# A change to a kernel

A Trainium2 kernel in raw Bass. Each change is traced through the code before it is run; then its result is given, and at the end why.

## The inputs

The reference program's inputs, by name, type and shape:

~~~text
x: float32 [4, 512, 256]
ctx_1024: float32 [4, 64, 256]
L0_xattn_Wv: float32 [256, 256]
L0_xattn_Wk: float32 [256, 256]
L0_xattn_Wq: float32 [256, 256]
L0_xattn_Wo: float32 [256, 256]
L0_xattn_bo: float32 [256]
L0_ffn_router_w: float32 [256, 8]
L0_ffn_router_b: float32 [8]
L0_ffn_w1: float32 [8, 256, 512]
L0_ffn_b1: float32 [8, 512]
L0_ffn_w2: float32 [8, 512, 256]
L0_ffn_b2: float32 [8, 256]
L0_ffn_sw1: float32 [2, 256, 512]
L0_ffn_sb1: float32 [2, 512]
L0_ffn_sw2: float32 [2, 512, 256]
L0_ffn_sb2: float32 [2, 256]
~~~

## The kernel

This version passes the check below. Parts that the changes do not touch are left out, as marked.

~~~python
import numpy as np
import concourse.bass as bass
from concourse import mybir
from contextlib import ExitStack
F32 = mybir.dt.float32
F32R = mybir.dt.float32r
BF16 = mybir.dt.bfloat16
I32 = mybir.dt.int32
U32 = mybir.dt.uint32
ALU = mybir.AluOpType
ACT = mybir.ActivationFunctionType
AX = mybir.AxisListType
P = 128
B, S, D = 4, 512, 256
TOK = B * S
NT = TOK // P
TPB = S // P
L = 64
NH, HD = 16, 16
C = D // P
HPC = P // HD
NJ = NH // 2
# ... lines 23 to 28 stand in the diff
XG_ROWS = FILL_ROW + P
TILES = (2 * TOK + NE * (P - 1)) // P
SKIP = 2 * TOK + 4096
def attention(nc, ios, keep, scratch):
    (x, ctx, Wv, Wk, Wq, Wo, bo, rw, rb, sb2) = ios
    p12, counts, metas = keep
    x1_d, xt_d, xg_d = scratch
    with ExitStack() as es:
        def sb(name, shape, dt=F32):
            return es.enter_context(nc.sbuf_tensor(name, shape, dt))
        def sem(name):
            return es.enter_context(nc.semaphore(name))
        xres = sb("xres", [P, NT, D])
        wraw = sb("wraw", [P, 4, C, D])
        craw = sb("craw", [P, C, D])
        WT = sb("WT", [P, 4, C, D])
        ctxT = sb("ctxT", [P, C, B * L])
        ctxT2 = sb("ctxT2", [P, C, B, 2, L])
        KT = sb("KT", [P, C, B, L])
        Vsb = sb("Vsb", [P, B, D])
        Kbd = sb("Kbd", [P, 2, C, HPC, L])
        Vbd = sb("Vbd", [P, 2, NJ, P])
        maskK = sb("maskK", [P, HPC])
        maskV = sb("maskV", [P, 4, HPC])
        ident = sb("ident", [P, P])
        tri = sb("tri", [P, P], BF16)
        ones = sb("ones", [P, P], BF16)
        bo_bc = sb("bo_bc", [P, D])
        rb_bc = sb("rb_bc", [P, NE])
        sb2_bc = sb("sb2_bc", [P, NSH, D])
        sbh = sb("sbh", [P, D])
        rws = sb("rws", [P, C, NE])
        iota8 = sb("iota8", [P, NE])
        ebase = sb("ebase", [P, NE])
        ids = sb("ids", [P, 2, NT], I32)
        half = sb("half", [P, 1])
# ... lines 65 to 68 left out
        st2 = sb("st2", [P, NT, 6])
        mv2 = sb("mv2", [P, NT, 2])
        ve2 = sb("ve2", [P, NT])
# ... lines 72 to 74 left out
        QT = sb("QT", [P, 2, C, P])
# ... lines 76 to 79 left out
        PT = sb("PT", [P, 2, NJ, P])
        OT = sb("OT", [P, 2, C, P])
        x1 = sb("x1", [P, 2, D])
        x1s = sb("x1s", [P, 2, D])
        rows = sb("rows", [P, 2, 2, TPB, ROW])
        x2T = sb("x2T", [P, 2, C, P])
        gates = sb("gates", [P, TPB, NE])
# ... lines 87 to 90 left out
        ohs = sb("ohs", [P, NT, NE], BF16)
        ohc = sb("ohc", [P, TPB + 1, NE], BF16)
        gd = sb("gd", [P, TPB])
        ge = sb("ge", [P, TPB])
# ... lines 95 to 100 left out
        psS = es.enter_context(nc.psum_tensor("psS", [P, 2, C, 512], F32))
        psP = es.enter_context(nc.psum_tensor("psP", [P, NJ, P], F32))
        psA = es.enter_context(nc.psum_tensor("psA", [P, 512], F32))
        psD = es.enter_context(nc.psum_tensor("psD", [P, 512], F32))
        psW = psS[:, :, :, :].rearrange("p a c n -> p (a c) n")
        ld_w, ld_c, ld_small = sem("ld_w"), sem("ld_c"), sem("ld_small")
        ld_x = [sem(f"ld_x{b}") for b in range(B)]
# ... lines 108 to 111 left out
        kbd_ready, vbd_ready = sem("kbd_ready"), sem("vbd_ready")
        st1_done, mv1_done, ve1_done, rs1_done, xn_done = sem("st1_done"), sem("mv1_done"), sem("ve1_done"), sem("rs1_done"), sem("xn_done")
        xnt_psum, xnt_sb, qt_psum, qt_sb = sem("xnt_psum"), sem("xnt_sb"), sem("qt_psum"), sem("qt_sb")
        scores_done, max_done, shift_done, exp_done = sem("scores_done"), sem("max_done"), sem("shift_done"), sem("exp_done")
        sum_done, inv_done, probs_done = sem("sum_done"), sem("inv_done"), sem("probs_done")
        pt_psum, pt_sb, ot_psum, ot_sb = sem("pt_psum"), sem("pt_sb"), sem("ot_psum"), sem("ot_sb")
        att_psum, x1_done, x1s_done, x1_stored = sem("att_psum"), sem("x1_done"), sem("x1s_done"), [sem(f"x1_stored{i}") for i in range(2)]
        xbo_done, sbh_done, small_done = sem("xbo_done"), sem("sbh_done"), sem("small_done")
        st2_done, mv2_done, ve2_done, rs2_done, rows_done = sem("st2_done"), sem("mv2_done"), sem("ve2_done"), sem("rs2_done"), sem("rows_done")
        x2t_psum, x2t_sb, x2t_stored = sem("x2t_psum"), sem("x2t_sb"), [sem(f"x2t_stored{i}") for i in range(2)]
        gates_psum, gates_done = sem("gates_psum"), sem("gates_done")
        ids_done = sem("ids_done")
        route, gap_ready, exp2_done, ohs_ready, ranks_psum = sem("route"), sem("gap_ready"), sem("exp2_done"), sem("ohs_ready"), sem("ranks_psum")
        ranks_read, slots_ready, scattered, total_psum = sem("ranks_read"), sem("slots_ready"), [sem(f"scattered{i}") for i in range(2)], sem("total_psum")
        block = es.enter_context(nc.Block())
        @block.sync
        def _(sp):
            for m, w in enumerate((Wq, Wk, Wv, Wo)):
                sp.dma_start(wraw[:, m], w.rearrange("(c p) e -> p c e", p=P)).then_inc(ld_w, 16)
            for b in range(B):
                sp.dma_start(xres[:, b * TPB:(b + 1) * TPB], x[b].rearrange("(t p) d -> p t d", p=P)).then_inc(ld_x[b], 16)
            for g in range(NT):
                sp.wait_ge(x1s_done, g + 1)
                sp.dma_start(x1_d[g], x1s[:, g % 2]).then_inc(x1_stored[g % 2], 16)
                sp.wait_ge(x2t_sb, g + 1)
                sp.dma_start(xt_d[:, :, g * P:(g + 1) * P], x2T[:, g % 2]).then_inc(x2t_stored[g % 2], 16)
# ... lines 138 to 141 left out
        def _(pool):
# ... lines 143 to 145 left out
            pool.memset(tri[:], 1.0).then_inc(consts, 1)
            pool.memset(ones[:], 1.0).then_inc(consts, 1)
# ... lines 148 to 153 left out
            pool.affine_select(out=tri[:], in_=tri[:], compare_op=ALU.is_ge, fill=0.0, base=-1,
                               pattern=[[1, P]], channel_multiplier=-1).then_inc(consts, 1)
            pool.affine_select(out=maskK[:], in_=maskK[:], compare_op=ALU.is_ge, fill=0.0, base=0,
                               pattern=[[-HD, HPC]], channel_multiplier=1).then_inc(consts, 1)
            pool.affine_select(out=maskV[:], in_=maskV[:], compare_op=ALU.is_ge, fill=0.0, base=0,
                               pattern=[[2 * L, 4], [-L, HPC]], channel_multiplier=1).then_inc(consts, 1)
            pool.iota(iota8[:], pattern=[[1, NE]], base=0, channel_multiplier=0,
                      allow_small_or_imprecise_dtypes=True).then_inc(consts, 1)
            pool.iota(ebase[:], pattern=[[CAP, NE]], base=0, channel_multiplier=0,
                      allow_small_or_imprecise_dtypes=True).then_inc(consts, 1)
            pool.iota(ids[:, 0, :], pattern=[[P, NT]], base=0, channel_multiplier=1).then_inc(consts, 1)
            pool.iota(ids[:, 1, :], pattern=[[P, NT]], base=TOK, channel_multiplier=1).then_inc(consts, 1)
            pool.iota(filler[:, D:D + 1].bitcast(I32), pattern=[[0, 1]], base=SKIP, channel_multiplier=1).then_inc(consts, 1)
            pool.wait_ge(consts, 17)
            pool.affine_select(out=maskK[:], in_=maskK[:], compare_op=ALU.is_ge, fill=0.0, base=HD - 1,
                               pattern=[[HD, HPC]], channel_multiplier=-1).then_inc(consts, 1)
            pool.affine_select(out=maskV[:], in_=maskV[:], compare_op=ALU.is_ge, fill=0.0, base=L - 1,
                               pattern=[[-2 * L, 4], [L, HPC]], channel_multiplier=-1).then_inc(consts, 1)
            pool.dma_start(xg_d[FILL_ROW:FILL_ROW + P, :], filler[:]).then_inc(fillers, 16)
            pool.wait_ge(ld_small, 16 * 4)
            pool.tensor_tensor(out=sbh[:], in0=sb2_bc[:, 0], in1=sb2_bc[:, 1], op=ALU.add).then_inc(small_done, 1)
            pool.wait_ge(small_done, 1)
            pool.tensor_scalar(out=sbh[:], in0=sbh[:], scalar1=1.0 / NSH, scalar2=None, op0=ALU.mult).then_inc(small_done, 1)
            pool.wait_ge(small_done, 2)
            def k_diagonal(b):
                if b == 0:
                    pool.wait_ge(kv_sb, C)
                    pool.wait_ge(consts, 19)
                if b >= 2:
                    pool.wait_ge(scores_done, TPB * (b - 1))
                for c in range(C):
                    pool.tensor_tensor(out=Kbd[:, b % 2, c], in0=KT[:, c, b].unsqueeze(1).to_broadcast([P, HPC, L]),
                                       in1=maskK[:].unsqueeze(2).to_broadcast([P, HPC, L]), op=ALU.mult).then_inc(kbd_ready, 1)
            k_diagonal(0)
            def rstd1(g):
                pool.wait_ge(ve1_done, g + 1)
# ... lines 190 to 216 stand in the diff
                    pool.wait_ge(ids_done, b + 1)
                    pool.wait_ge(slots_ready, b + 1)
                    for t in range(TPB):
                        for k in range(2):
                            pool.indirect_dma_start(xg_d, bass.IndirectOffsetOnAxis(ap=slots[:, b % 2, k, t:t + 1], axis=0),
                                                    rows[:, b % 2, k, t, :], None).then_inc(scattered[b % 2], 16)
            for parity in range(2):
                pool.wait_ge(scattered[parity], 16 * NT)
            pool.wait_ge(fillers, 16)
        @block.scalar
        def _(act):
            nc.scalar.dma_start(craw[:], ctx.rearrange("(r b) k e -> (b k) r e", b=2)).then_inc(ld_c, 16)
            nc.scalar.dma_start(bo_bc[:], bo.partition_broadcast(P)).then_inc(ld_small, 16)
            nc.scalar.dma_start(rb_bc[:], rb.partition_broadcast(P)).then_inc(ld_small, 16)
            nc.scalar.dma_start(sb2_bc[:], sb2.partition_broadcast(P)).then_inc(ld_small, 16)
            nc.scalar.dma_start(rws[:], rw.rearrange("(c p) e -> p c e", p=P)).then_inc(ld_small, 16)
            for m in range(4):
                act.wait_ge(wt_psum, m + 1)
                nc.scalar.activation(WT[:, m], psW[:, m].rearrange("p (c f) -> p c f", c=C), ACT.Copy).then_inc(wt_sb, 1)
            act.wait_ge(ctxt_psum, 1)
            nc.scalar.activation(ctxT[:], psA[:, :].rearrange("p (c n) -> p c n", c=C), ACT.Copy).then_inc(ctxt_sb, 1)
            for c in range(C):
                nc.scalar.activation(ctxT2[:, c], psA[:, c * 256:(c + 1) * 256].rearrange("p (b k) -> p b k", b=B).unsqueeze(2).to_broadcast([P, B, 2, L]),
                                     ACT.Copy).then_inc(ctxt_sb, 1)
            act.wait_ge(kv_psum, 1)
            nc.scalar.activation(KT[:, 0], psP[:, 0:2].rearrange("p a (b k) -> p (a b) k", k=L), ACT.Copy, scale=float(HD) ** -0.5).then_inc(kv_sb, 1)
            nc.scalar.activation(KT[:, 1], psP[:, 4:6].rearrange("p a (b k) -> p (a b) k", k=L), ACT.Copy, scale=float(HD) ** -0.5).then_inc(kv_sb, 1)
            act.wait_ge(kv_psum, 2)
            nc.scalar.activation(Vsb[:], psW[:, :, 0:D], ACT.Copy).then_inc(kv_sb, 1)
            def xnt_evac(g):
                act.wait_ge(xnt_psum, g + 1)
                if g >= 2:
                    act.wait_ge(qt_psum, g - 1)
                nc.scalar.activation(xnT[:, g % 2], psA[:, 0:D].rearrange("p (c n) -> p c n", c=C), ACT.Copy).then_inc(xnt_sb, 1)
            def qt_evac(g):
                act.wait_ge(qt_psum, g + 1)
                if g >= 2:
                    act.wait_ge(scores_done, g - 1)
# ... lines 255 to 289 stand in the diff
            def stats(g):
                b = g // TPB
                if g % TPB == 0:
                    dve.wait_ge(ld_x[b], 16)
                nc.vector.bn_stats(st1[:, g], xres[:, g]).then_inc(st1_done, 1)
            def norm1(g):
                dve.wait_ge(rs1_done, g + 1)
                if g >= 2:
                    dve.wait_ge(xnt_psum, g - 1)
                nc.vector.tensor_scalar(out=xn[:, g % 2], in0=xres[:, g], scalar1=mv1[:, g, 0:1], scalar2=rs1[:, g:g + 1],
                                        op0=ALU.subtract, op1=ALU.mult).then_inc(xn_done, 1)
            def aggregate(g):
                dve.wait_ge(st1_done, g + 1)
# ... lines 303 to 309 stand in the diff
            norm1(0)
            norm1(1)
            def v_diagonal(b):
                if b == 0:
                    dve.wait_ge(kv_sb, C + 1)
                    dve.wait_ge(consts, 19)
                if b >= 2:
                    dve.wait_ge(ot_psum, TPB * (b - 1))
                for c in range(C):
                    nc.vector.tensor_tensor(out=Vbd[:, b % 2, 4 * c:4 * c + 4].rearrange("p j (h d) -> p j h d", d=HD),
                                            in0=Vsb[:, b, c * P:(c + 1) * P].rearrange("p (h d) -> p h d", d=HD).unsqueeze(1).to_broadcast([P, 4, HPC, HD]),
                                            in1=maskV[:].unsqueeze(3).to_broadcast([P, 4, HPC, HD]), op=ALU.mult).then_inc(vbd_ready, 1)
            v_diagonal(0)
            routed = [0]
            def chain(ins):
                routed[0] += 1
                ins.then_inc(route, 1)
                dve.wait_ge(route, routed[0])
            chain(nc.vector.memset(ohc[:, 0], 0.0))
            def choose(b):
                dve.wait_ge(gates_done, TPB * (b + 1))
                for t in range(TPB):
                    ins = nc.vector.max(out=top[:, t], in_=gates[:, t])
                chain(ins)
                for t in range(TPB):
                    ins = nc.vector.max_index(out=topi[:, t], in_max=top[:, t], in_values=gates[:, t])
                chain(ins)
                nc.vector.tensor_tensor(out=gd[:], in0=top[:, :, 1], in1=top[:, :, 0], op=ALU.subtract).then_inc(gap_ready, 1)
                chain(nc.vector.tensor_copy(topf[:].rearrange("p k t -> p t k"), topi[:, :, 0:2]))
                for k in range(2):
                    ins = nc.vector.tensor_tensor(out=oh[:, k], in0=iota8[:].unsqueeze(1).to_broadcast([P, TPB, NE]),
                                                  in1=topf[:, k].unsqueeze(2).to_broadcast([P, TPB, NE]), op=ALU.is_equal)
                chain(ins)
                chain(nc.vector.tensor_tensor(out=ohs[:, b * TPB:(b + 1) * TPB], in0=oh[:, 0], in1=oh[:, 1], op=ALU.add))
                for t in range(TPB):
                    ins = nc.vector.tensor_tensor(out=ohc[:, t + 1], in0=ohc[:, t], in1=ohs[:, b * TPB + t], op=ALU.add)
                    if t < TPB - 1:
                        chain(ins)
                ins.then_inc(ohs_ready, 1)
            def place(b):
                dve.wait_ge(ranks_psum, b + 1)
                nc.vector.tensor_tensor(out=rk[:], in0=psD[:, 384:384 + TPB * NE].rearrange("p (t e) -> p t e", e=NE),
                                        in1=ebase[:].unsqueeze(1).to_broadcast([P, TPB, NE]), op=ALU.add).then_inc(ranks_read, 1)
                dve.wait_ge(ranks_read, b + 1)
                for k in range(2):
                    ins = nc.vector.tensor_tensor(out=pk[:, k], in0=oh[:, k], in1=rk[:], op=ALU.mult)
                chain(ins)
                chain(nc.vector.reduce_sum(slotf[:], pk[:], axis=AX.X))
                if b >= 2:
                    dve.wait_ge(scattered[b % 2], 16 * 2 * TPB * (b // 2))
                nc.vector.tensor_copy(slots[:, b % 2], slotf[:]).then_inc(slots_ready, 1)
                dve.wait_ge(exp2_done, b + 1)
                chain(nc.vector.tensor_scalar(out=ge1[:], in0=ge[:], scalar1=1.0, scalar2=None, op0=ALU.add))
                chain(nc.vector.reciprocal(p12[:, 0, b * TPB:(b + 1) * TPB], ge1[:]))
# ... lines 364 to 386 stand in the diff
                        dve.wait_ge(x1s_done, g - 1)
                    nc.vector.tensor_tensor(out=x1[:, g % 2], in0=psD[:, 0:D], in1=xres[:, g], op=ALU.add).then_inc(x1_done, 1)
                if s < NT:
                    if s >= 3:
                        dve.wait_ge(pt_psum, s - 2)
# ... lines 392 to 407 stand in the diff
                        dve.wait_ge(scattered[b % 2], 16 * 2 * TPB * (b // 2))
# ... lines 409 to 431 stand in the diff
        def _(pe):
            pe.wait_ge(consts, 17)
            pe.wait_ge(ld_w, 16 * 4)
            for m in range(4):
                for c in range(C):
                    for f in range(C):
                        last = nc.tensor.transpose(psW[:, m, c * D + f * P:c * D + (f + 1) * P], wraw[:, m, f, c * P:(c + 1) * P], ident[:])
                last.then_inc(wt_psum, 1)
            pe.wait_ge(ld_c, 16)
            for c in range(C):
                for r in range(C):
                    last = nc.tensor.transpose(psA[:, c * 256 + r * P:c * 256 + (r + 1) * P], craw[:, r, c * P:(c + 1) * P], ident[:])
            last.then_inc(ctxt_psum, 1)
            pe.wait_ge(ctxt_sb, 1 + C)
            pe.wait_ge(wt_sb, 4)
            for f in range(C):
                for c in range(C):
                    last = nc.tensor.matmul(psP[:, 4 * f:4 * f + 2].rearrange("p a n -> p (a n)"), WT[:, 1, c, f * P:(f + 1) * P], ctxT[:, c],
                                            start=(c == 0), stop=(c == C - 1))
            last.then_inc(kv_psum, 1)
            for b in range(B):
                for c in range(C):
                    last = nc.tensor.matmul(psW[:, b, 0:D], ctxT2[:, c, b].rearrange("p a k -> p (a k)"), WT[:, 2, c],
                                            start=(c == 0), stop=(c == C - 1))
            last.then_inc(kv_psum, 1)
            def xn_transpose(g):
                pe.wait_ge(xn_done, g + 1)
                for c in range(C):
                    last = nc.tensor.transpose(psA[:, c * P:(c + 1) * P], xn[:, g % 2, c * P:(c + 1) * P], ident[:])
                last.then_inc(xnt_psum, 1)
            def queries(g):
                pe.wait_ge(xnt_sb, g + 1)
                for f in range(C):
                    for c in range(C):
                        last = nc.tensor.matmul(psA[:, D + f * P:D + (f + 1) * P], WT[:, 0, c, f * P:(f + 1) * P], xnT[:, g % 2, c],
                                                start=(c == 0), stop=(c == C - 1))
                last.then_inc(qt_psum, 1)
# ... lines 469 to 491 stand in the diff
                    if s % TPB == 0:
                        pe.wait_ge(kbd_ready, C * (b + 1))
                    pe.wait_ge(qt_sb, s + 1)
                    if s >= 2:
                        pe.wait_ge(shift_done, s - 1)
                    for c in range(C):
                        last = nc.tensor.matmul(psS[:, s % 2, c], QT[:, s % 2, c], Kbd[:, b % 2, c].rearrange("p h k -> p (h k)"),
                                                start=True, stop=True)
# ... lines 500 to 505 stand in the diff
                    if g >= 1:
                        pe.wait_ge(pt_sb, g)
# ... lines 508 to 553 stand in the diff
HALF = 256
NQ = TOK // HALF
def shared_experts(nc, ios, keep, scratch):
    (w1, w2, sw1, sb1, sw2) = ios
    w_hi, w_lo, counts, row_tab, exp_tab, tabs_ready = keep
    x1_d, xt_d, xg_d, acc_d = scratch
    with ExitStack() as es:
        def sb(name, shape, dt=F32):
            return es.enter_context(nc.sbuf_tensor(name, shape, dt))
        def sem(name):
            return es.enter_context(nc.semaphore(name))
        s_hi = sb("s_hi", [P, NSH, WPE], F32R)
        s_lo = sb("s_lo", [P, NSH, WPE], F32R)
        raw = sb("raw", [P, 2, WPE // 2])
        xt = sb("xt", [P, 2, C, HALF])
        xt_hi = sb("xt_hi", [P, 2, C, HALF], F32R)
        xt_lo = sb("xt_lo", [P, 2, C, HALF], F32R)
        g = sb("g", [P, 2, HALF])
        h_hi = sb("h_hi", [P, NSH, HC, HALF], F32R)
        h_lo = sb("h_lo", [P, NSH, HC, HALF], F32R)
        x1 = sb("x1b", [P, 2, D])
        acc = sb("accs", [P, 2, D])
        sb1T = sb("sb1T", [P, NSH, HC])
        filler = sb("filler2", [P, ROW])
        tile_f = sb("tile_f", [1, TILES])
        ntf = sb("ntf", [1, NE])
        nti = sb("nti", [1, 2, NE], I32)
        cum = sb("cum", [1, NE])
        onef = sb("onef", [1, NE])
        past = sb("past", [1, 2, NE, TILES])
        exp_f = sb("exp_f", [1, TILES])
        row_f = sb("row_f", [1, 3, TILES])
        fill_f = sb("fill_f", [1, 2, NE])
        fill_i = sb("fill_i", [1, NE], I32)
        psH = es.enter_context(nc.psum_tensor("psH", [P, 4, 512], F32))
        psY = es.enter_context(nc.psum_tensor("psY", [P, 4, 512], F32))
# ... lines 590 to 653 left out
        def _(act):
            nc.scalar.dma_start(sb1T[:], sb1.rearrange("s (p c) -> p s c", p=P)).then_inc(b1_in, 16)
            done = [0]
            def split(n):
                act.wait_ge(raw_in[n % 2], 16 * (n // 2 + 1))
                nc.scalar.activation(piece_target(0, n), raw[:, n % 2], ACT.Copy).then_inc(hi_done, 1)
            def x1_load(q):
                for u in range(2):
# ... lines 662 to 664 left out
                    nc.scalar.dma_start(x1[:, u], x1_d[t]).then_inc(x1_in[u], 16)
# ... lines 666 to 668 left out
            for q in range(NQ):
# ... lines 670 to 673 left out
                nc.scalar.activation(xt_hi[:, q % 2], xt[:, q % 2], ACT.Copy).then_inc(xhi_done, 1)
# ... lines 675 to 693 left out
        def _(dve):
# ... lines 695 to 701 left out
            chain(V.tensor_scalar(out=nti[:, 0], in0=counts[0:1, :], scalar1=float(P - 1), scalar2=None, op0=ALU.add))
            chain(V.tensor_scalar(out=nti[:, 1], in0=nti[:, 0], scalar1=P.bit_length() - 1, scalar2=None, op0=ALU.arith_shift_right))
            chain(V.tensor_copy(ntf[:], nti[:, 1]))
            chain(V.tensor_tensor_scan(out=cum[:], data0=onef[:], data1=ntf[:], initial=0.0, op0=ALU.mult, op1=ALU.add))
# ... lines 706 to 708 left out
            V.tensor_tensor(out=fill_f[:, 1], in0=fill_f[:, 0], in1=counts[0:1, :], op=ALU.add)
# ... lines 710 to 715 left out
            chain(V.scalar_tensor_tensor(out=row_f[:, 0], in0=row_f[:, 1], scalar=float(P), in1=row_f[:, 2], op0=ALU.mult, op1=ALU.add))
            chain(V.tensor_scalar(out=row_f[:, 1], in0=row_f[:, 0], scalar1=-1.0, scalar2=float(FILL_ROW), op0=ALU.mult, op1=ALU.add))
            chain(V.tensor_tensor(out=row_f[:, 2], in0=row_f[:, 1], in1=past[:, 0, NE - 1], op=ALU.mult))
            chain(V.tensor_tensor(out=row_f[:, 1], in0=row_f[:, 0], in1=row_f[:, 2], op=ALU.add))
            V.tensor_copy(row_tab[:], row_f[:, 1]).then_inc(tabs_ready, 1)
            V.tensor_copy(exp_tab[:], exp_f[:]).then_inc(tabs_ready, 1)
            for q in range(NQ):
# ... lines 723 to 732 left out
                for u in range(2):
# ... lines 734 to 738 left out
                    V.scalar_tensor_tensor(out=acc[:, u], in0=psY[:, (q % 2) * 2 + u, 0:D], scalar=1.0 / NSH, in1=x1[:, u],
                                           op0=ALU.mult, op1=ALU.add).then_inc(acc_done, 1)
        @block.tensor
        def _(pe):
            for q in range(NQ):
                for s in range(NSH):
# ... lines 745 to 748 left out
                    for c in range(HC):
# ... lines 750 to 753 left out
                        for ch in range(C):
                            w = slice(ch * HF + c, (ch + 1) * HF, HC)
                            for a, b in ((s_lo, xt_hi), (s_hi, xt_lo), (s_hi, xt_hi)):
                                last = nc.tensor.matmul(psH[:, n % 4, 0:HALF], a[:, s, w], b[:, q % 2, ch], start=(k == 0), stop=(k == 3 * C - 1))
                                k += 1
                        last.then_inc(h_psum, 1)
                for s in range(NSH):
# ... lines 761 to 763 left out
                    for u in range(2):
                        for c in range(HC):
                            w = slice(C * HF + c * D, C * HF + (c + 1) * D)
                            for k, (a, b) in enumerate(((h_hi, s_lo), (h_lo, s_hi), (h_hi, s_hi))):
                                last = nc.tensor.matmul(psY[:, (q % 2) * 2 + u, 0:D], a[:, s, c, u * P:(u + 1) * P], b[:, s, w],
                                                        start=(s == 0 and c == 0 and k == 0), stop=(s == NSH - 1 and c == HC - 1 and k == 2))
                    last.then_inc(y_psum, 1)
def routed_experts(nc, ios, keep, scratch, out):
# ... lines 772 to 774 left out
    with ExitStack() as es:
        def sb(name, shape, dt=F32):
            return es.enter_context(nc.sbuf_tensor(name, shape, dt))
        def sem(name):
            return es.enter_context(nc.semaphore(name))
# ... lines 780 to 782 left out
        NXB, NYB = 8, 4
# ... lines 784 to 795 left out
        ps = es.enter_context(nc.psum_tensor("ps3", [P, 8, 512], F32))
# ... lines 797 to 833 left out
        def _(act):
            nc.scalar.dma_start(b1T[:], b1.rearrange("e (p c) -> p e c", p=P)).then_inc(small, 16)
            nc.scalar.dma_start(b2_bc[:], b2.partition_broadcast(P)).then_inc(small, 16)
            for t in range(-1, TILES + 1):
                if t + 1 < TILES:
# ... lines 839 to 842 left out
                    nc.scalar.activation(x_hi[:, n % 2], ps[:, n % 2, 0:D].rearrange("p (c n) -> p c n", c=C), ACT.Copy).then_inc(xhi_done, 1)
                if 0 <= t < TILES:
# ... lines 845 to 847 left out
                    nc.scalar.activation(hpre[:, t % 2], ps[:, 2 + t % 2], ACT.Copy).then_inc(hpre_done, 1)
# ... lines 849 to 863 left out
        def _(dve):
# ... lines 865 to 867 left out
            for t in range(-1, TILES + 2):
# ... lines 869 to 873 left out
                if 1 <= t <= TILES:
# ... lines 875 to 879 left out
                    V.tensor_tensor(out=hb[:, n % 2], in0=ps[:, 4 + n % 2].rearrange("p (c n) -> p c n", c=HC),
                                    in1=b1T[:, bass.ds(e, 1), :].squeeze(1).unsqueeze(2).to_broadcast([P, HC, P]), op=ALU.add).then_inc(hb_done, 1)
# ... lines 882 to 884 left out
                if 2 <= t:
# ... lines 886 to 890 left out
                    V.tensor_tensor(out=y[:, n % NYB], in0=ps[:, 6 + n % 2, 0:D], in1=b2_bc[:, bass.ds(e, 1), :].squeeze(1),
                                    op=ALU.add).then_inc(y_done, 1)
            for t in range(NT):
                dve.wait_ge(yin_in[t % 4], 32 * (t // 4 + 1))
                V.scalar_tensor_tensor(out=ain[:, t % 4], in0=yin[:, t % 4, 0], scalar=p12[:, 0, t:t + 1], in1=ain[:, t % 4],
                                       op0=ALU.mult, op1=ALU.add).then_inc(half_done, 1)
# ... lines 897 to 899 left out
                V.scalar_tensor_tensor(out=fin[:, t % 4], in0=yin[:, t % 4, 1], scalar=p12[:, 1, t:t + 1], in1=ain[:, t % 4],
                                       op0=ALU.mult, op1=ALU.add).then_inc(fin_done, 1)
        @block.tensor
        def _(pe):
            pe.wait_ge(cst, 2)
            pe.wait_ge(tabs_ready, 2)
            def x_transpose(n):
# ... lines 907 to 909 left out
                for c in range(C):
                    last = nc.tensor.transpose(ps[:, n % 2, c * P:(c + 1) * P], xg[:, n % NXB, c * P:(c + 1) * P], ident[:])
                last.then_inc(xt_psum, 1)
            x_transpose(0)
            for t in range(TILES + 2):
                if t + 1 < TILES:
                    x_transpose(t + 1)
                if t < TILES:
# ... lines 918 to 922 left out
                    for c in range(C):
                        for a, b in ((x_hi, w_lo), (x_lo, w_hi), (x_hi, w_hi)):
                            last = nc.tensor.matmul(ps[:, 2 + t % 2], a[:, t % 2, c], b[:, bass.ds(e, 1), c * HF:(c + 1) * HF].squeeze(1),
                                                    start=(k == 0), stop=(k == 3 * C - 1))
                            k += 1
                    last.then_inc(hid_psum, 1)
                if 1 <= t <= TILES:
# ... lines 930 to 933 left out
                    for c in range(HC):
                        last = nc.tensor.transpose(ps[:, 4 + n % 2, c * P:(c + 1) * P], hpre[:, n % 2, c:HF:HC], ident[:])
                    last.then_inc(ht_psum, 1)
                if 2 <= t:
# ... lines 938 to 943 left out
                    for c in range(HC):
                        for a, b in ((h_hi, w_lo), (h_lo, w_hi), (h_hi, w_hi)):
                            last = nc.tensor.matmul(ps[:, 6 + n % 2, 0:D], a[:, n % 2, c],
# ... lines 947 to 949 left out
                    last.then_inc(res_psum, 1)
def build(nc, a, out):
# ... lines 952 to 956 left out
    with ExitStack() as es:
        def sb(name, shape, dt=F32):
            return es.enter_context(nc.sbuf_tensor(name, shape, dt))
# ... lines 960 to 976 left out
def kernel(**inputs):
# ... lines 978 to 985 left out
    out = nc.dram_tensor("out", (B, S, D), F32, kind="ExternalOutput").ap()
# ... lines 987 to 989 left out
~~~

## The check

Each version is built for the chip and then run in the instruction-level simulator with its race detector on. The run must end, and the outputs must be finite and agree with the reference within bounds. A version can fail by a data race, a semaphore race, a deadlock, NaN or inf, wrong values, a read of memory that it has not written, or a refusal by the build. The simulator fills memory that was never written with NaN and refuses most reads of bytes that still belong to an earlier tile.

## Change 1, to the kernel above

~~~diff
--- before.py
+++ after.py
@@ -23,6 +23,7 @@
 NE, NSH, HF = 8, 2, 512
 HC = HF // P
 EPS = 1e-5
+LAST = 8
 ROW = D + 4
 CAP = TOK + P
 FILL_ROW = NE * CAP
@@ -190,27 +191,27 @@
                 pool.tensor_tensor(out=rs1[:, g:g + 1], in0=ve1[:, g:g + 1], in1=half[:], op=ALU.pow).then_inc(rs1_done, 1)
             for g in range(TPB):
                 rstd1(g)
-            for s in range(NT + 6):
-                if s % TPB == 1 and s // TPB + 1 < B:
-                    k_diagonal(s // TPB + 1)
-                if s + TPB < NT:
-                    rstd1(s + TPB)
-                if 4 <= s < NT + 4:
-                    g = s - 4
+            for s in range(NT + LAST):
+                if 5 <= s < NT + 5:
+                    g = s - 5
                     pool.wait_ge(ve2_done, g + 1)
                     pool.tensor_tensor(out=rs2[:, g:g + 1], in0=ve2[:, g:g + 1], in1=half[:], op=ALU.pow).then_inc(rs2_done, 1)
+                if 1 <= s and s + TPB - 1 < NT:
+                    rstd1(s + TPB - 1)
                 if 1 <= s <= NT:
                     g = s - 1
                     pool.wait_ge(inv_done, g + 1)
                     pool.tensor_tensor(out=Pr[:, g % 3], in0=Pr[:, g % 3], in1=inv[:, g % 2].unsqueeze(2).to_broadcast([P, NH, L]),
                                        op=ALU.mult).then_inc(probs_done, 1)
-                if 4 <= s < NT + 4:
-                    g = s - 4
+                if s % TPB == 1 and s // TPB + 1 < B:
+                    k_diagonal(s // TPB + 1)
+                if 5 <= s < NT + 5:
+                    g = s - 5
                     if g >= 2:
                         pool.wait_ge(x1_stored[g % 2], 16 * (g // 2))
                     pool.tensor_tensor(out=x1s[:, g % 2], in0=x1[:, g % 2], in1=sbh[:], op=ALU.add).then_inc(x1s_done, 1)
-                b = (s - 6) // TPB
-                if s >= 6 + 3 and (s - 6) % TPB == 3:
+                if s >= 7 + 3 and (s - 7) % TPB == 3:
+                    b = (s - 7) // TPB
                     if b >= 2:
                         pool.wait_ge(scattered[b % 2], 16 * 2 * TPB * (b // 2))
                     pool.tensor_copy(rows[:, b % 2, :, :, D].bitcast(I32), ids[:, :, b * TPB:(b + 1) * TPB]).then_inc(ids_done, 1)
@@ -255,35 +256,35 @@
                 nc.scalar.activation(QT[:, g % 2], psA[:, D:2 * D].rearrange("p (c n) -> p c n", c=C), ACT.Copy).then_inc(qt_sb, 1)
             xnt_evac(0)
             qt_evac(0)
-            for s in range(NT + 6):
+            for s in range(NT + LAST):
+                if s >= 7 + 3 and (s - 7) % TPB == 3:
+                    act.wait_ge(gap_ready, (s - 7) // TPB + 1)
+                    nc.scalar.activation(ge[:], gd[:], ACT.Exp).then_inc(exp2_done, 1)
                 if s + 1 < NT:
                     xnt_evac(s + 1)
                     qt_evac(s + 1)
                 if s < NT:
                     act.wait_ge(shift_done, s + 1)
                     nc.scalar.activation(Pr[:, s % 3], Pr[:, s % 3], ACT.Exp).then_inc(exp_done, 1)
+                if 3 <= s < NT + 3:
+                    g = s - 3
+                    act.wait_ge(ot_psum, g + 1)
+                    if g >= 2:
+                        act.wait_ge(att_psum, g - 1)
+                    nc.scalar.activation(OT[:, g % 2], psA[:, D:2 * D].rearrange("p (c n) -> p c n", c=C), ACT.Copy).then_inc(ot_sb, 1)
                 if 2 <= s < NT + 2:
                     g = s - 2
                     act.wait_ge(pt_psum, g + 1)
                     if g >= 2:
                         act.wait_ge(ot_psum, g - 1)
                     nc.scalar.activation(PT[:, g % 2], psP[:], ACT.Copy).then_inc(pt_sb, 1)
-                if 4 <= s < NT + 4:
-                    g = s - 4
+                if 5 <= s < NT + 5:
+                    g = s - 5
                     act.wait_ge(x2t_psum, g + 1)
                     if g >= 2:
                         act.wait_ge(gates_psum, g - 1)
                         act.wait_ge(x2t_stored[g % 2], 16 * (g // 2))
                     nc.scalar.activation(x2T[:, g % 2], psA[:, 0:D].rearrange("p (c n) -> p c n", c=C), ACT.Copy).then_inc(x2t_sb, 1)
-                if 2 <= s < NT + 2:
-                    g = s - 2
-                    act.wait_ge(ot_psum, g + 1)
-                    if g >= 2:
-                        act.wait_ge(att_psum, g - 1)
-                    nc.scalar.activation(OT[:, g % 2], psA[:, D:2 * D].rearrange("p (c n) -> p c n", c=C), ACT.Copy).then_inc(ot_sb, 1)
-                if s >= 5 + 3 and (s - 5) % TPB == 3:
-                    act.wait_ge(gap_ready, (s - 5) // TPB + 1)
-                    nc.scalar.activation(ge[:], gd[:], ACT.Exp).then_inc(exp2_done, 1)
         @block.vector
         def _(dve):
             dve.wait_ge(ld_small, 16 * 4)
@@ -303,7 +304,7 @@
                 nc.vector.bn_aggr(mv1[:, g], st1[:, g]).then_inc(mv1_done, 1)
                 dve.wait_ge(mv1_done, g + 1)
                 nc.vector.tensor_scalar(out=ve1[:, g:g + 1], in0=mv1[:, g, 1:2], scalar1=EPS, scalar2=None, op0=ALU.add).then_inc(ve1_done, 1)
-            for g in range(TPB):
+            for g in range(TPB + 1):
                 stats(g)
             for g in range(TPB):
                 aggregate(g)
@@ -364,23 +365,13 @@
                 chain(nc.vector.tensor_tensor(out=p12[:, 1, b * TPB:(b + 1) * TPB], in0=p12[:, 0, b * TPB:(b + 1) * TPB], in1=ge[:], op=ALU.mult))
                 if b + 1 < B:
                     chain(nc.vector.tensor_copy(ohc[:, 0], ohc[:, TPB]))
-            for s in range(NT + 7):
-                if s >= 6 + 3 and (s - 6) % TPB == 3:
-                    place((s - 6) // TPB)
-                if 5 <= s < NT + 5:
-                    g = s - 5
-                    dve.wait_ge(gates_psum, g + 1)
-                    nc.vector.tensor_tensor(out=gates[:, g % TPB], in0=psD[:, D:D + NE], in1=rb_bc[:], op=ALU.add).then_inc(gates_done, 1)
-                    if g % TPB == TPB - 1:
-                        choose(g // TPB)
-                if s + TPB < NT:
-                    stats(s + TPB)
+            for s in range(NT + LAST):
                 if s < NT:
                     dve.wait_ge(scores_done, s + 1)
                     v = psS[:, s % 2].rearrange("p c (h k) -> p (c h) k", k=L)
                     nc.vector.reduce_max(mx[:, s % 2], v, axis=AX.X).then_inc(max_done, 1)
-                if 3 <= s < NT + 3:
-                    g = s - 3
+                if 4 <= s < NT + 4:
+                    g = s - 4
                     dve.wait_ge(att_psum, g + 1)
                     dve.wait_ge(xbo_done, g + 1)
                     if g >= 2:
@@ -392,16 +383,10 @@
                     dve.wait_ge(max_done, s + 1)
                     nc.vector.tensor_tensor(out=Pr[:, s % 3], in0=v, in1=mx[:, s % 2].unsqueeze(2).to_broadcast([P, NH, L]),
                                             op=ALU.subtract).then_inc(shift_done, 1)
-                    nc.vector.tensor_tensor(out=xres[:, s], in0=xres[:, s], in1=bo_bc[:], op=ALU.add).then_inc(xbo_done, 1)
-                if 3 <= s < NT + 3:
-                    dve.wait_ge(x1_done, g + 1)
-                    nc.vector.bn_stats(st2[:, g], x1[:, g % 2]).then_inc(st2_done, 1)
-                if s + TPB < NT:
-                    aggregate(s + TPB)
                 if s + 2 < NT:
                     norm1(s + 2)
-                if 4 <= s < NT + 4:
-                    g = s - 4
+                if 5 <= s < NT + 5:
+                    g = s - 5
                     b, t = g // TPB, g % TPB
                     dve.wait_ge(rs2_done, g + 1)
                     if b >= 2 and t == 0:
@@ -409,23 +394,40 @@
                     for k in range(2):
                         nc.vector.tensor_scalar(out=rows[:, b % 2, k, t, 0:D], in0=x1[:, g % 2], scalar1=mv2[:, g, 0:1],
                                                 scalar2=rs2[:, g:g + 1], op0=ALU.subtract, op1=ALU.mult).then_inc(rows_done, 1)
-                if s % TPB == 1 and s // TPB + 1 < B:
+                if s < NT:
+                    nc.vector.tensor_tensor(out=xres[:, s], in0=xres[:, s], in1=bo_bc[:], op=ALU.add).then_inc(xbo_done, 1)
+                if 4 <= s < NT + 4:
+                    g = s - 4
+                    dve.wait_ge(x1_done, g + 1)
+                    nc.vector.bn_stats(st2[:, g], x1[:, g % 2]).then_inc(st2_done, 1)
+                if s + TPB < NT:
+                    aggregate(s + TPB)
+                if s % TPB == 3 and s // TPB + 1 < B:
                     v_diagonal(s // TPB + 1)
-                if 3 <= s < NT + 3:
-                    g = s - 3
-                    dve.wait_ge(st2_done, g + 1)
-                    nc.vector.bn_aggr(mv2[:, g], st2[:, g]).then_inc(mv2_done, 1)
                 if s < NT:
                     dve.wait_ge(exp_done, s + 1)
                     nc.vector.reduce_sum(sm[:, s % 2], Pr[:, s % 3], axis=AX.X).then_inc(sum_done, 1)
-                if 3 <= s < NT + 3:
-                    dve.wait_ge(mv2_done, g + 1)
-                    nc.vector.tensor_scalar(out=ve2[:, g:g + 1], in0=mv2[:, g, 1:2], scalar1=EPS, scalar2=None, op0=ALU.add).then_inc(ve2_done, 1)
+                if 4 <= s < NT + 4:
+                    dve.wait_ge(st2_done, g + 1)
+                    nc.vector.bn_aggr(mv2[:, g], st2[:, g]).then_inc(mv2_done, 1)
+                if s + TPB + 1 < NT:
+                    stats(s + TPB + 1)
                 if s < NT:
                     dve.wait_ge(sum_done, s + 1)
                     if s >= 2:
                         dve.wait_ge(probs_done, s - 1)
                     nc.vector.reciprocal(inv[:, s % 2], sm[:, s % 2]).then_inc(inv_done, 1)
+                if 4 <= s < NT + 4:
+                    dve.wait_ge(mv2_done, g + 1)
+                    nc.vector.tensor_scalar(out=ve2[:, g:g + 1], in0=mv2[:, g, 1:2], scalar1=EPS, scalar2=None, op0=ALU.add).then_inc(ve2_done, 1)
+                if s >= 7 + 3 and (s - 7) % TPB == 3:
+                    place((s - 7) // TPB)
+                if 6 <= s < NT + 6:
+                    n = s - 6
+                    dve.wait_ge(gates_psum, n + 1)
+                    nc.vector.tensor_tensor(out=gates[:, n % TPB], in0=psD[:, D:D + NE], in1=rb_bc[:], op=ALU.add).then_inc(gates_done, 1)
+                    if n % TPB == TPB - 1:
+                        choose(n // TPB)
             dve.wait_ge(total_psum, 1)
             nc.vector.tensor_copy(counts[:], psD[:, 0:NE]).then_inc(metas, 1)
         @block.tensor
@@ -469,23 +471,23 @@
             xn_transpose(0)
             queries(0)
             pe.wait_ge(kv_sb, C + 1)
-            for s in range(NT + 6):
-                if 3 <= s < NT + 3:
-                    g = s - 3
+            for s in range(NT + LAST):
+                if 4 <= s < NT + 4:
+                    g = s - 4
                     pe.wait_ge(ot_sb, g + 1)
-                    if s >= 5:
-                        pe.wait_ge(gates_done, s - 4)
-                    if s >= 6 + 3 and (s - 6) % TPB == 3:
-                        pe.wait_ge(ranks_read, (s - 6) // TPB + 1)
+                    if s >= 7:
+                        pe.wait_ge(gates_done, s - 6)
+                    if s >= 8 + 3 and (s - 8) % TPB == 3:
+                        pe.wait_ge(ranks_read, (s - 8) // TPB + 1)
                     for c in range(C):
                         last = nc.tensor.matmul(psD[:, 0:D], OT[:, g % 2, c], WT[:, 3, c], start=(c == 0), stop=(c == C - 1))
                     last.then_inc(att_psum, 1)
                 if s + 1 < NT:
+                    if s >= 6:
+                        pe.wait_ge(x2t_sb, s - 5)
+                    elif s >= 4:
+                        pe.wait_ge(ot_sb, s - 3)
                     pe.wait_ge(qt_sb, s + 1)
-                    if s >= 3:
-                        pe.wait_ge(ot_sb, s - 2)
-                    if s >= 5:
-                        pe.wait_ge(x2t_sb, s - 4)
                     xn_transpose(s + 1)
                 if s < NT:
                     b = s // TPB
@@ -500,6 +502,40 @@
                     last.then_inc(scores_done, 1)
                 if s + 1 < NT:
                     queries(s + 1)
+                if 6 <= s < NT + 6:
+                    g = s - 6
+                    pe.wait_ge(x2t_sb, g + 1)
+                    pe.wait_ge(x1_done, min(s - 3, NT))
+                    if s >= 7:
+                        pe.wait_ge(gates_done, s - 6)
+                    if s >= 8 + 3 and (s - 8) % TPB == 3:
+                        pe.wait_ge(ranks_read, (s - 8) // TPB + 1)
+                    for c in range(C):
+                        last = nc.tensor.matmul(psD[:, D:D + NE], x2T[:, g % 2, c], rws[:, c], start=(c == 0), stop=(c == C - 1))
+                    last.then_inc(gates_psum, 1)
+                if s >= 7 + 3 and (s - 7) % TPB == 3:
+                    b = (s - 7) // TPB
+                    pe.wait_ge(ohs_ready, b + 1)
+                    pe.wait_ge(gates_done, TPB * (b + 1))
+                    for t in range(TPB):
+                        o = psD[:, 384 + t * NE:384 + (t + 1) * NE]
+                        nc.tensor.matmul(o, tri[:], ohs[:, b * TPB + t], start=True, stop=False)
+                        last = nc.tensor.matmul(o, ones[:], ohc[:, t], start=False, stop=True)
+                    last.then_inc(ranks_psum, 1)
+                if 3 <= s < NT + 3:
+                    g = s - 3
+                    b = g // TPB
+                    if g % TPB == 0:
+                        pe.wait_ge(vbd_ready, C * (b + 1))
+                    pe.wait_ge(pt_sb, g + 1)
+                    pe.wait_ge(qt_sb, min(s + 2, NT))
+                    if s >= 6:
+                        pe.wait_ge(x2t_sb, s - 5)
+                    for c in range(C):
+                        for j in range(4):
+                            last = nc.tensor.matmul(psA[:, D + c * P:D + (c + 1) * P], Vbd[:, b % 2, 4 * c + j], PT[:, g % 2, 4 * c + j],
+                                                    start=(j == 0), stop=(j == 3))
+                    last.then_inc(ot_psum, 1)
                 if 2 <= s < NT + 2:
                     g = s - 2
                     pe.wait_ge(probs_done, g + 1)
@@ -508,46 +544,14 @@
                     for j in range(NJ):
                         last = nc.tensor.transpose(psP[:, j], Pr[:, g % 3, 2 * j:2 * j + 2].rearrange("p h k -> p (h k)"), ident[:])
                     last.then_inc(pt_psum, 1)
-                if 4 <= s < NT + 4:
-                    g = s - 4
+                if 5 <= s < NT + 5:
+                    g = s - 5
                     b, t = g // TPB, g % TPB
                     pe.wait_ge(rows_done, 2 * (g + 1))
-                    pe.wait_ge(qt_sb, min(s + 2, NT))
+                    pe.wait_ge(ot_sb, min(s - 2, NT))
                     for c in range(C):
                         last = nc.tensor.transpose(psA[:, c * P:(c + 1) * P], rows[:, b % 2, 0, t, c * P:(c + 1) * P], ident[:])
                     last.then_inc(x2t_psum, 1)
-                if 2 <= s < NT + 2:
-                    g = s - 2
-                    b = g // TPB
-                    if g % TPB == 0:
-                        pe.wait_ge(vbd_ready, C * (b + 1))
-                    pe.wait_ge(pt_sb, g + 1)
-                    pe.wait_ge(qt_sb, min(s + 2, NT))
-                    if s >= 4:
-                        pe.wait_ge(x2t_sb, s - 3)
-                    for c in range(C):
-                        for j in range(4):
-                            last = nc.tensor.matmul(psA[:, D + c * P:D + (c + 1) * P], Vbd[:, b % 2, 4 * c + j], PT[:, g % 2, 4 * c + j],
-                                                    start=(j == 0), stop=(j == 3))
-                    last.then_inc(ot_psum, 1)
-                if 4 <= s < NT + 4:
-                    g = s - 4
-                    pe.wait_ge(x2t_sb, g + 1)
-                    if s < NT + 3:
-                        pe.wait_ge(x1_done, s - 2)
-                    for c in range(C):
-                        last = nc.tensor.matmul(psD[:, D:D + NE], x2T[:, g % 2, c], rws[:, c], start=(c == 0), stop=(c == C - 1))
-                    last.then_inc(gates_psum, 1)
-                if s >= 5 + 3 and (s - 5) % TPB == 3:
-                    b = (s - 5) // TPB
-                    pe.wait_ge(ohs_ready, b + 1)
-                    if s < NT + 3:
-                        pe.wait_ge(x1_done, s - 2)
-                    for t in range(TPB):
-                        o = psD[:, 384 + t * NE:384 + (t + 1) * NE]
-                        nc.tensor.matmul(o, tri[:], ohs[:, b * TPB + t], start=True, stop=False)
-                        last = nc.tensor.matmul(o, ones[:], ohc[:, t], start=False, stop=True)
-                    last.then_inc(ranks_psum, 1)
             pe.wait_ge(slots_ready, B)
             nc.tensor.matmul(psD[:, 0:NE], ones[:], ohc[:, TPB], start=True, stop=True).then_inc(total_psum, 1)
 WPE = C * HF + HC * D
~~~

### Trace

1. The hunks in order.
- Constants: `LAST = 8`, loop length 24 (NT = 16).
- Pool: rs2 and x1s move to g = s-5, rstd1 to s+3 placed early, k_diagonal after probs, ids and scatter to s = 10, 14, 18, 22.
- ACT: the `ge` Exp moves to the head of those steps. OT moves to g = s-3, before PT. x2T moves to s-5.
- DVE prologue: stats for 0..4.
- DVE loop: x1 at s-4, rows at s-5, stats(s+5), v_diagonal at s%4==3, and place and gates (n = s-6) at the end.
- PE: att at s-4, gates at s-6, ranks at s = 10, 14, 18, 22, OT at s-3, PT at s-2, x2T at s-5. Waits on psA and psD change.

2. Coverage of the input statistics. The prologue gives stats 0..4, and the loop gives s+5 for s = 0..10, which is 5..15. aggregate(s+4) needs st1_done s+5. At s=0 that is 5, from the prologue. At s=1 it is 6, from stats(5) at step 0. rstd1(s+3) runs for s = 1..12, covering 4..15, and needs DVE step s-1. norm1(s+2) at s=2 needs rs1_done 5, given at Pool step 1. xres[:, s] gains bo at step s; norm1(s) ran at s-2 and stats(s) earlier still. All counts are present.

3. Can psA, one 2 KiB bank, have PE writing while ACT reads? PE order in step s is xn_transpose(s+1), queries(s+1), OT(s-3), x2T(s-5). ACT order is xnT(s+1), QT(s+1), OT(s-3), x2T(s-5).
- xn_transpose: at s=4 `pe.wait_ge(ot_sb, s - 3)` is 1, and OT(0) was the last write. At s=5 it is 2, covering OT(1). At s=6 `x2t_sb, s - 5` is 1, covering x2T(0), and att already waited ot_sb 3. At s=14 it is x2t_sb 9, covering x2T(8).
- queries waits xnt_sb s+2.
- OT waits `qt_sb, min(s + 2, NT)`, with x2t_sb s-5 from s=6.
- x2T waits `ot_sb, min(s - 2, NT)`: at s=5 that is 3, covering OT(2) just written. At s=20 it is 16, and the preceding x2T(14) was drained by the gates wait x2t_sb 15.
Every write to the bank therefore follows the last evacuation.

4. psD is one bank written by att, gates, ranks and the total, and read by DVE. Is att(1) at s=5 free to overwrite before x1 add(0)? No x1_done wait precedes it on PE. It waits ot_sb 2. ACT evacuates OT(1) at step 4 after exp(4), which needs shift_done 5, and DVE issues shift(4) after x1 add(0). The Trainium skill gives the VectorE queue as strict FIFO, and its next op starts after the pipe empties unless not held; the data visibility warning concerns a read-after-write. Here an older read must have finished. DVE also passes `dve.wait_ge(max_done, s + 1)`, which names an older instruction and so adds nothing. Is there firmer evidence? In DVE step 4 x1 add(0) is followed by the shift, whose increment fires at its own completion on that FIFO, so the read is over. att(2) at s=6 goes the same way through ot_sb 3 and shift_done 6. From s=7, the previous step's gates waited x1_done s-4, a direct wait.

5. gates(s-6): `pe.wait_ge(x1_done, min(s - 3, NT))` is 3 at s=6, after att(2) is written, so the read of att(2) is over. At s=7 it is 4, with gates_done 1. att at s=7 also waits gates_done 1, so gates(0) has been read. At s=19 the value is 16.

6. ranks at s=10: gates(4) has just been written and not yet read, while ranks waits only gates_done 4. Could DVE read gates(4) during the ranks matmuls? In DVE step 10 `place` stands first and waits ranks_psum 1; the gates read follows. x1_done 7 already covers x1 add(6). At s=11, att(7) waits gates_done 5 and ranks_read `(11-8)//4+1` = 1, so place(0) has read. At s=15 it is 2 and at s=19 it is 3. At s=22 ranks(3) follows gates_done 16; the total then waits slots_ready 4. The rank columns 384..415 are disjoint from 0..263. Each start clears the bank's bits, but no other group is open, and each tri/ones pair is adjacent.

7. Deadlock, at middle step s=10.
- ACT starts with gap_ready 1 from choose(0) at DVE step 9, which needs gates_psum 4 of PE step 9. That needs x2t_sb 4 (ACT step 8) and x1_done 6 (DVE step 9, after scores(9), which PE issues before gates).
- PE step 10: ot_sb 7 and x2t_sb 5 come from ACT step 9; xnt_sb 12 from ACT step 10; ohs_ready 1 from DVE step 9.
- DVE step 10: x1s_done 5 (Pool step 9), rs2_done 6 (Pool step 10, placed first, needing ve2_done 6 from DVE step 9), probs_done 9 (Pool step 9), exp2_done 1 (ACT step 10 head).
- Pool then blocks on slots_ready 1, given by place(0) in DVE step 10, which asks nothing later of Pool.
- PE x2T(5) needs rows_done 12 of DVE step 10 and ot_sb 8 of ACT step 10; that OT evacuation needs exp(10) and OT(7), both earlier.
No cycle appears.

8. First and last trips. At s=6, x1_done 3 needs x1s_done 1 from Pool step 5: rs2(0), rstd1(8) with ve1_done 9 from DVE step 4, probs(4), and k_diagonal(2) with scores_done 4 follow in that step, after earlier producers only; then x1s(0). At the tail, rows(15) runs at 20, gates(15) and choose(3) at 21, place(3) and scatter at 22, with 23 idle for them. Loop length 24 suffices.

9. Buffer reuse.
- x1 slot: add(g) at g+4 waits x1s_done g-1; rows(g-2) ran at DVE step g+3.
- PT: ot_psum g-1. OT: att_psum g-1, att(g-2) being at step g+2. x2T: gates_psum g-1 and x2t_stored.
- Pr: shift waits pt_psum s-2.
- Vbd: at s=7 b=2 waits ot_psum 4 (PE step 6); at s=11 b=3 waits ot_psum 8 (PE step 10). First use of b=1, at PE step 7, waits vbd_ready 4 from DVE step 3.
- rows for b=2 at step 13 waits scattered[0] 128, issued at Pool step 10.
- gates slot 0 is rewritten at step 10, after choose(0) chained its reads.

10. Does `g` stay right in DVE? rows sets s-5, but the bn_stats block resets `g = s - 4` before bn_aggr and ve2, and gates uses `n`. Same-engine reads wait st2_done, mv2_done and sum_done. x1s has no x1_done wait, yet Pool waited ve2_done g+1, which descends from x1_done. Pool's `b` is assigned inside the branch that uses it.

11. Semaphores keep one producer stream each; the parity pairs keep their totals, 16·NT per scattered semaphore. No operand shape or engine changes, so nothing new faces the build rules.

12. Weighing: no fault was met. The riskiest access is PE's ranks write to psD at s=10 beside the unread gates(4); place standing ahead of the gates read, with `dve.wait_ge(ranks_psum, b + 1)`, closes it. Second is att(1) at s=5, ordered only through shift_done and ot_sb. The forecast is that this version passes.

Verdict before the run: it passes the check (chance of passing: 90 in 100).

### Result

The version passed the check.

## Why change 1 passed

A near version deadlocked:

~~~text
DeadlockException: Deadlock detected!
simulate(): machine quiescent with 27 timeline(s) still parked — deadlock:
  core 0 I-1659: parked on SemWait { wait: SyncWait { sync_type: semaphore, id: 151, ant_name: Some("rows_done"), wait_mode: sem_ge_imm, wait_value: Some(2), wait_reg: None }, receive_overhead_ns: 12 }
  core 0 I-192: parked on SemWait { wait: SyncWait { sync_type: semaphore, id: 121, ant_name: Some("ve1_done"), wait_mode: sem_ge_imm, wait_value: Some(10), wait_reg: None }, receive_overhead_ns: 35 }
[cut]
~~~

From that version to this one:

~~~diff
--- before.py
+++ after.py
@@ -193,10 +193,10 @@
                 rstd1(g)
             for s in range(NT + LAST):
-                if s + TPB < NT:
-                    rstd1(s + TPB)
                 if 5 <= s < NT + 5:
                     g = s - 5
                     pool.wait_ge(ve2_done, g + 1)
                     pool.tensor_tensor(out=rs2[:, g:g + 1], in0=ve2[:, g:g + 1], in1=half[:], op=ALU.pow).then_inc(rs2_done, 1)
+                if 1 <= s and s + TPB - 1 < NT:
+                    rstd1(s + TPB - 1)
                 if 1 <= s <= NT:
                     g = s - 1
~~~

The order could most easily have broken between Pool and DVE at step 5. DVE's `rows` writes for g = 0 wait for `rs2_done` 1, and `aggregate(9)`, the only source of `ve1_done` 10, stands after them on DVE.

In the near version Pool began step 5 with `rstd1(s + TPB)`, that is rstd1(9), which waits for `ve1_done` 10. The pow that gives `rs2_done` 1 stood behind it. Pool waited for aggregate(9), DVE for rs2(0). The message shows two effects: a wait for `ve1_done` 10, and one for `rows_done` 2, PE's wait before the transpose of rows(0). The DVE wait on `rs2_done` is in no printed message line; it follows from the code.

Here Pool issues rs2(0) first; it needs `ve2_done` 1 from DVE step 4. Then `rstd1(s + TPB - 1)` is rstd1(8), and needs `ve1_done` 9 from aggregate(8), also DVE step 4. norm1(8) comes at DVE step 6, so one step less of lead suffices. Whether the swap or the smaller index alone would do was not run.

The rule comes from the code: an in-order stream must not wait for a value whose producer waits for a later instruction of that stream.

On a chip. No chip run of this version is shown, and a pass in the simulator leaves that open.

The trace in hindsight. The forecast was right. Step 8 decided it: it takes Pool step 5 with rs2(0) first and "rstd1(8) with ve1_done 9 from DVE step 4". Step 7 does the same for rs2 at step 10 but leaves out rstd1(13), which needs `ve1_done` 14 from DVE step 9.

One slip: step 6 says "ranks waits only gates_done 4"; the block also waits `pe.wait_ge(ohs_ready, b + 1)`, value 1 at s = 10, which step 7 lists. The conclusion stands.

The other counts hold on recount. Step 12 ranks psD as riskiest and does not name the Pool order, the place where the near version hung. The pass settles the psD and psA doubts for the checker only.

To carry over. When a software pipeline gains a stage, check at the first trip of the new stage that each wait at the head of an engine's step is met by work the other engine issues before it waits for this step's own output.
